# A change to a kernel

A Trainium2 kernel in raw Bass. Each change is traced through the code before it is run; then its result is given, and at the end why.

## The inputs

From the reference program:

~~~python
kernel_name = 'mk_lm_tower_d1_tok_ids1024_r4_e821d6'
~~~

The reference program's inputs, by name, type and shape:

~~~text
x: int32 [8, 512]
L0_tok_codebook: float32 [2048, 256]
L0_tok_W1: float32 [256, 1024]
L0_tok_b1: float32 [1024]
L0_tok_W2: float32 [1024, 256]
L0_tok_b2: float32 [256]
L0_attn_Wq: float32 [128, 1024]
L0_attn_Wk: float32 [128, 256]
L0_attn_Wv: float32 [128, 256]
L0_attn_Wo: float32 [1024, 256]
L0_attn_q_phase_angle: float32 [16]
L0_attn_alibi_log_slopes: float32 [16]
L0_ffn_U1: float32 [256, 64]
L0_ffn_V1: float32 [64, 1024]
L0_ffn_b1: float32 [1024]
L0_ffn_U2: float32 [1024, 64]
L0_ffn_V2: float32 [64, 256]
L0_ffn_b2: float32 [256]
~~~

## The kernel

This version passes the check below. Parts that the changes do not touch are left out, as marked.

~~~python
import concourse.bass as bass
from concourse import mybir
from contextlib import ExitStack
F32 = mybir.dt.float32
F32R = mybir.dt.float32r
I32 = mybir.dt.int32
U32 = mybir.dt.uint32
ALU = mybir.AluOpType
ACT = mybir.ActivationFunctionType
P = 128
ROWS, DIM, HID = 2048, 256, 1024
B, T = 8, 512
NT = T // P
HEADS, D, KVH = 16, 64, 4
REP = HEADS // KVH
PAIRS = HEADS // 2
RANK, FF = 64, 1024
KD = DIM // P
KH = HID // P
KF = FF // P
EPS = 1e-5
TRI = T * (NT + 1) // 2
ROW = DIM + P + KVH * D
MASKED = 1e30
LEAST_SLOPE = 1e-10
Q_AT = {3: 0, 0: 512, 2: 640, 1: 1024}
P_AT = {3: 0, 0: 513, 2: 642, 1: 1027}
K_AT = {0: 0, 1: 512, 3: 896, 2: 1024}
Q_ORDER = (3, 2, 0, 1)
SUM_AT = {q: n for n, q in enumerate(Q_ORDER)}
UNITS = ((3,), (2, 0), (1,))
UNIT_AT = {3: 0, 2: 0, 0: 384, 1: 0}
UNIT_DONE = (2, 6, 8)
PAIR_ORDER = [(q, e, u) for u in range(len(UNITS)) for e in range(2) for q in UNITS[u]]
PAIR_NO = {(q, e): n for n, (q, e, u) in enumerate(PAIR_ORDER)}
def lm_tower(nc, x, codebook, W1, b1, W2, b2, Wq, Wk, Wv, Wo, angle, log_slope, U1, V1, c1, U2, V2, c2, out):
    table = nc.dram_tensor("token_table", (ROWS, ROW), F32, kind="Internal").ap()
    early_rows = nc.dram_tensor("early_rows", (ROWS, DIM + P), F32, kind="Internal").ap()
    early_values = nc.dram_tensor("early_values", (ROWS, KVH * D), F32, kind="Internal").ap()
    with ExitStack() as ctx:
        def sem(name):
            return ctx.enter_context(nc.semaphore(name))
        def sb(name, shape, dt=F32):
            return ctx.enter_context(nc.sbuf_tensor(name, shape, dt))
# ... lines 45 to 68 left out
        ps = ctx.enter_context(nc.psum_tensor("ps", [P, 8 * 512], F32))
        def bank(n):
            return ps[:, n * 512:(n + 1) * 512]
# ... lines 72 to 75 left out
def token_table(nc, part, env):
    g = env
    bank, ident, causal, slope = g["bank"], g["ident"], g["causal"], g["slope"]
    def sem(name):
        return part.enter_context(nc.semaphore(name))
    def sb(name, shape, dt=F32):
        return part.enter_context(nc.sbuf_tensor(name, shape, dt))
    CH = 512
    NC = ROWS // CH
    STEPS = NC * KH
    BEHIND, HID_RING = 2, 4
# ... lines 87 to 122 left out
    def hid_bank(n):
        return bank(n % 2)
    def ct_bank(k):
        return bank(2 + k)
    def row_bank(t):
        return bank(4 + t)[:, 0:DIM]
    def twice(t, n):
        return t.rearrange("p (n d) -> p n d", n=n).unsqueeze(2).broadcast_to([P, n, 2, D])
    def w1_part(n):
        return n % KD, slice(n // KD * HID // 2, (n // KD + 1) * HID // 2)
# ... lines 133 to 140 left out
    TURN_AT, VALUES_AT = 6, 7
    with nc.Block() as block:
        @block.sync
        def _(sp):
            def load_rows(i):
                if i >= 2:
                    sp.wait_ge(ct_full, KD * (i - 1))
                sp.dma_start(rows[:, i % 2, :, :], g["codebook"][i * CH:(i + 1) * CH, :].rearrange("(t p) n -> p t n", p=P))\
                    .then_inc(rows_in[i % 2], 16)
# ... lines 150 to 178 left out
            def step(ins):
                steps[0] += 1
                ins.then_inc(pool_step, 1)
                pool.wait_ge(pool_step, steps[0])
# ... lines 183 to 216 left out
            def ct_highs(i):
                for k in range(KD):
                    act.wait_ge(ct_full, KD * i + k + 1)
                    if i >= 2:
                        act.wait_ge(hid_full, KH * (i - 1))
                    act.activation(ct_hi[:, i % 2, k, :], ct_bank(k), ACT.Copy).then_inc(ct_high, 1)
            def tok_highs(i):
                act.wait_ge(tok_full, i + 1)
                if i >= 1:
                    act.wait_ge(v_full, 2 * i)
                act.activation(tok_hi, ct_bank(0), ACT.Copy).then_inc(tok_high, 1)
            def keep_values(i):
                if i >= 1:
                    act.wait_ge(g["values_in"], 16 * i)
                    act.wait_ge(g["right_in"], 16 * i)
                for n in range(2):
                    act.wait_ge(v_full, 2 * i + n + 1)
                    act.activation(vals[:, 2 * n:2 * n + 2, :], ct_bank(1 - n).rearrange("p (t c) -> p t c", t=2),
                                   ACT.Copy).then_inc(v_kept, 1)
# ... lines 236 to 274 left out
        def _(dve):
            steps = [0]
            def step(ins):
                steps[0] += 1
                ins.then_inc(v_step, 1)
                dve.wait_ge(v_step, steps[0])
            def ct_lows(i):
                for k in range(KD):
                    dve.wait_ge(ct_high, KD * i + k + 1)
                    dve.tensor_tensor(ct_lo[:, i % 2, k, :], ct_bank(k), ct_hi[:, i % 2, k, :].bitcast(F32), ALU.subtract)\
                        .then_inc(ct_low, 1)
            def keep_rows(i):
                for n in range(2):
# ... lines 288 to 297 left out
                    dve.tensor_tensor(made[:, 2 * n:2 * n + 2, 0:DIM], both,
                                      b2_row[:, :].unsqueeze(1).broadcast_to([P, 2, DIM]), ALU.add).then_inc(row_kept, 1)
            def norm_front(i):
                dve.wait_ge(row_kept, 2 * i + 2)
                if i >= 1:
                    dve.wait_ge(guess_done, i)
                for t in range(NT):
                    ins = dve.bn_stats(row_stats[:, t, :], made[:, t, 0:DIM])
                step(ins)
                for t in range(NT):
                    ins = dve.bn_aggr(row_mv[:, t, :], row_stats[:, t, :])
                step(ins)
                dve.tensor_scalar(var[:, :], row_mv[:, :, 1], EPS, None, ALU.add).then_inc(var_done, 1)
            def norm_back(i):
                dve.wait_ge(guess_done, i + 1)
# ... lines 313 to 326 left out
            def tok_lows(i):
                dve.wait_ge(tok_high, i + 1)
                dve.tensor_tensor(tok_lo, ct_bank(0), tok_hi.bitcast(F32), ALU.subtract).then_inc(tok_low, 1)
# ... lines 330 to 343 left out
            for n in range(STEPS):
# ... lines 345 to 365 left out
                if n in halves:
# ... lines 367 to 369 left out
                    if n == 6:
                        low.then_inc(wv_low, 1)
                if n == 13:
                    dve.wait_ge(trig_out, 3)
# ... lines 374 to 402 left out
        def _(pe):
            def turn_rows(i):
                pe.wait_ge(rows_in[i % 2], 16 * (i // 2 + 1))
                if i >= 1:
                    pe.wait_ge(ct_low, KD * i)
                if i >= 3:
                    pe.wait_ge(v_kept, 2 * (i - 2))
                for k in range(KD):
                    for t in range(NT):
                        mm = pe.transpose(ct_bank(k)[:, t * P:(t + 1) * P], rows[:, i % 2, t, k * P:(k + 1) * P], ident[:, :])
                    mm.then_inc(ct_full, 1)
            def first_product(n):
# ... lines 415 to 420 left out
                for k in range(KD):
                    if n == 0 or n == KH // 2:
                        pe.wait_ge(w1_low, n // (KH // 2) * KD + k + 1)
                    pe.matmul(hid_bank(n), w1_hi[:, k, cols], ct_hi[:, i % 2, k, :], start=k == 0, stop=False)
# ... lines 425 to 443 left out
            def turn_tokens(i):
                pe.wait_ge(tok_normed, i + 1)
                pe.wait_ge(ct_low, KD * min(i + 3, NC))
                for t in range(NT):
                    mm = pe.transpose(ct_bank(0)[:, t * P:(t + 1) * P], tokens[t], ident[:, :])
                mm.then_inc(tok_full, 1)
            def make_values(i):
                pe.wait_ge(tok_low, i + 1)
                pe.wait_ge(wv_low, 1)
                for t in range(NT):
                    dst = ct_bank(1 - t // 2)[:, t % 2 * DIM:(t % 2 + 1) * DIM]
                    at = slice(t * P, (t + 1) * P)
                    pe.matmul(dst, tok_hi[:, at], wv_hi, start=True, stop=False)
                    pe.matmul(dst, tok_lo[:, at], wv_hi, start=False, stop=False)
                    mm = pe.matmul(dst, tok_hi[:, at], wv_lo, start=False, stop=True)
                    if t % 2 == 1:
                        mm.then_inc(v_full, 1)
# ... lines 461 to 468 left out
                    second_product(n - BEHIND)
                if KH <= n < STEPS and n % KH == TURN_AT:
                    turn_tokens(n // KH - 1)
                if KH <= n < STEPS and n % KH == VALUES_AT:
                    make_values(n // KH - 1)
            for n in range(30):
                pe.matmul(hid_bank(1), w1_hi[:, 0, 0:P], w1_hi[:, 0, 0:CH], start=True, stop=True)
ALL = B * HEADS
O_RING = 10
FF_RING = 4
ALL_PAIRS = ALL // 2
P_RING = 4
SLOTS = ALL_PAIRS + 2
def early(t):
    i, j = divmod(t, PAIRS)
    out = []
    if t + 1 < ALL_PAIRS:
        out.append(("q", t + 1, 0))
    if 1 <= i < B and j in (2, 3):
        out.append(("w", i - 1, 2 * (j - 2)))
    return out
def middle(t):
    i, j = divmod(t, PAIRS)
    return [({5: "y", 6: "u", 7: "d"}[j], i - 1, 0)] if 1 <= i < B and j in (5, 6, 7) else []
def late(t):
    i, j = divmod(t, PAIRS)
    out = []
    if t % 2 == 0 and t // 2 + 1 < ALL // REP:
        out.append(("k", t // 2 + 1, 0))
    if i + 1 < B and j == 3:
        out.append(("x", i + 1, 0))
    if 1 <= i < B:
        b = i - 1
        if j in (2, 3):
            out.append(("w", b, 2 * (j - 2) + 1))
        if j == 5:
            out.append(("y", b, 1))
        if j == 6:
            out += [("f", b, m) for m in range(4)]
            for m in (4, 6):
                out += [("g", b, m - 4), ("g", b, m - 3), ("f", b, m), ("f", b, m + 1)]
            out += [("g", b, m) for m in range(4, KF)]
        if j == 7:
            out.append(("d", b, 1))
    return out
def burst(t):
    return ("f", t // PAIRS - 1, 0) in late(t)
def layer(nc, part, env):
    g = env
    ident, causal, slope, bank, idx = g["ident"], g["causal"], g["slope"], g["bank"], g["idx"]
    def sem(name):
        return part.enter_context(nc.semaphore(name))
    def sb(name, shape, dt=F32):
        return part.enter_context(nc.sbuf_tensor(name, shape, dt))
# ... lines 523 to 542 left out
    turn_ps = g["ps"][:, 2 * 512:2 * 512 + TRI]
    o_bank, a_bank, c_bank = bank(5), bank(6), bank(7)
    y_bank = (c_bank, a_bank)
    rows_in, stored = sem("rows_in"), sem("stored")
    first_rows_in, first_values_in = sem("first_rows_in"), sem("first_values_in")
# ... lines 548 to 559 left out
    o_high, o_low = sem("o_high"), sem("o_low")
    w_full, h_added = sem("w_full"), sem("h_added")
    u_full, u_high, u_low = sem("u_full"), sem("u_high"), sem("u_low")
    ff_full, ff_made, ff_used = sem("ff_full"), sem("ff_made"), sem("ff_used")
    z_high, z_low = sem("z_high"), sem("z_low")
    d_full, d_added = sem("d_full"), sem("d_added")
    end_var, end_guess, end_xn = sem("end_var"), sem("end_guess"), sem("end_xn")
    end_y_full, end_y_high, end_y_low = sem("end_y_full"), sem("end_y_high"), sem("end_y_low")
    end_u_full, end_u_high, end_u_low = sem("end_u_full"), sem("end_u_high"), sem("end_u_low")
    end_f_full, end_f_made, end_g_full = sem("end_f_full"), sem("end_f_made"), sem("end_g_full")
    end_z_high, end_z_low, end_d_full, end_d_added = (sem("end_z_high"), sem("end_z_low"), sem("end_d_full"),
                                                      sem("end_d_added"))
    opening = [("x", 0, 0), ("k", 0, 0), ("q", 0, 0)]
    home = {("x", 0, 0): c_bank, ("q", 0, 0): bank(4)}
    every = [("k", 0, 0)] + [use for t in range(SLOTS) for use in early(t) + middle(t) + late(t)]
    def bank_of(kind, n, m):
        if (kind, n, m) in home:
            return home[kind, n, m]
        if kind in "qx" or (kind, m) in (("y", 1), ("f", 2), ("f", 6)) or kind == "k" and n % 2 == 0:
            return a_bank
        return c_bank
    before = {}
    for shared in (a_bank, c_bank):
        uses = [use for use in every if bank_of(*use) is shared and (use[0] not in "fg" or use[0] == "f" and use[2] in (2, 6)
                                                                    or use[0] == "g" and use[2] == 0)]
        before.update(zip(uses[1:], uses))
    emptied = {"q": lambda p, m: (q_low, p + 1), "k": lambda c, m: (k_low, c + 1),
               "x": lambda b, m: (x_low, b + 1),
               "w": lambda b, t: (h_added, NT * b + t + 1),
               "y": lambda b, k: (y_low, KD * b + k + 1), "u": lambda b, m: (u_low, b + 1),
               "f": lambda b, m: (ff_made, KF * b + m + 1),
               "g": lambda b, m: (z_low, b + 1), "d": lambda b, n: (d_added, 2 * b + n + 1)}
    def f_bank(n, m):
        return (bank(0), bank(1), a_bank, o_bank)[m % 4]
    def last_w(m):
        return bank(m)
    HALF = T // 2
    end_y = [g["ps"][:, a * 512:(a + 2) * 512].rearrange("p (k n) -> p k n", k=KD)[:, :, 0:HALF] for a in (6, 2)]
    end_u = [bank(4)[:, 0:HALF], bank(5)[:, 0:HALF]]
# ... lines 599 to 602 left out
    def cols(half):
        return slice(half * HALF, (half + 1) * HALF)
    def tiles(half):
        return slice(2 * half, 2 * half + 2)
    def end_ff(n):
        return ff[:, n % FF_RING, n // FF_RING % 2 * HALF:(n // FF_RING % 2 + 1) * HALF]
# ... lines 609 to 611 left out
    def value_bank(n):
        return bank(3 - n)
    with nc.Block() as block:
        @block.sync
        def _(sp):
# ... lines 617 to 621 left out
            for b in range(B - 1):
                sp.wait_ge(d_added, 2 * b + 2)
                sp.dma_start(g["out"][b:b + 1, :, :].rearrange("a (t p) n -> p (a t) n", p=P), h[:, b % 3, :, :])\
                    .then_inc(stored, 16)
# ... lines 626 to 632 left out
            def gather(b):
                if b >= 3:
                    pool.wait_ge(stored, 16 * (b - 2))
                if b == 1:
                    pool.wait_ge(g["left_in"], 16 * ROWS // T)
                    pool.wait_ge(g["right_in"], 16 * ROWS // T)
                for t in range(NT):
                    pool.indirect_dma_start(out=token_rows[:, b % 3, t, :], out_offset=None, in_=g["table"],
                                            in_offset=bass.IndirectOffsetOnAxis(ap=idx[:, b, t:t + 1].bitcast(U32), axis=0),
                                            bounds_check=ROWS - 1).then_inc(rows_in, 16)
            def root(name):
                pool.wait_ge(var_done, norm_no[name])
                pool.tensor_tensor(guess[:, :], var[:, :], minus_half[:, :], ALU.pow).then_inc(guess_done, 1)
            def normalize(t, u):
                pool.wait_ge(recip_done, len(UNITS) * t + u + 1)
                q = UNITS[u][0]
                for e in range(2):
                    s = 2 * t + e
                    at = probs[:, s % P_RING, P_AT[q]:P_AT[q] + P * (q + 1)]
                    ins = pool.tensor_scalar(at, at, recip[:, t % 2, e, SUM_AT[q]:SUM_AT[q] + 1], None, ALU.mult)
                    if u == len(UNITS) - 1:
                        ins.then_inc(normed, 1)
            def gather_first(columns, src, signal):
                for t in range(NT):
                    pool.indirect_dma_start(out=token_rows[:, 0, t, columns], out_offset=None, in_=src,
                                            in_offset=bass.IndirectOffsetOnAxis(ap=idx[:, 0, t:t + 1].bitcast(U32), axis=0),
                                            bounds_check=ROWS - 1).then_inc(signal, 16)
# ... lines 660 to 683 left out
        def _(act):
            def exps(t, u, heads=(0, 1)):
                for q, e, of in PAIR_ORDER:
                    if of == u and e in heads:
                        act.wait_ge(biased, 2 * NT * t + PAIR_NO[q, e] + 1)
                        ring, end = (2 * t + e) % P_RING, P_AT[q] + P * (q + 1)
                        at, least = probs[:, ring, P_AT[q]:end + 1], probs[:, ring, end:end + 1]
                        act.activation(at, at, ACT.Exp, bias=least, scale=-1.0,
                                       accum_out=sums[:, t % 2, e, SUM_AT[q]:SUM_AT[q] + 1]).then_inc(exped, 1)
            def move(s):
                act.wait_ge(turned, s + 1)
                if s >= 2:
                    act.wait_ge(valued, s - 1)
                act.activation(turned_sb[:, s % 2, :], turn_ps, ACT.Copy).then_inc(moved, 1)
            def high(kind, n, m):
                if kind == "q":
                    act.wait_ge(q_full, n + 1)
                    if n >= 2:
                        act.wait_ge(scored, len(UNITS) * (n - 1))
                    act.activation(q_hi[:, n % 2, :], bank_of("q", n, 0), ACT.Copy).then_inc(q_high, 1)
                if kind == "k":
                    act.wait_ge(k_full, n + 1)
                    if n >= 2:
                        act.wait_ge(scored, len(UNITS) * REP // 2 * (n - 1))
                    act.activation(k_hi[:, n % 2, :], bank_of("k", n, 0), ACT.Copy).then_inc(k_high, 1)
                if kind == "x":
                    act.wait_ge(x_full, n + 1)
                    act.activation(pos_hi[:, n % 2, :], bank_of("x", n, m), ACT.Copy).then_inc(x_high, 1)
                if kind == "y":
                    act.wait_ge(y_full, KD * n + m + 1)
                    if m == 0 and n >= 1:
                        act.wait_ge(d_full, 2 * n)
                    act.activation(y_hi[:, m, :], y_bank[m], ACT.Copy).then_inc(y_high, 1)
                if kind == "u":
                    act.wait_ge(u_full, n + 1)
                    act.activation(rank_both[:, :], c_bank, ACT.Copy).then_inc(u_high, 1)
                if kind == "f":
                    e = KF * n + m
                    act.wait_ge(ff_full, e + 1)
                    if e >= FF_RING:
                        act.wait_ge(ff_used, e - FF_RING + 1)
                    act.activation(ff[:, e % FF_RING, :], f_bank(n, m), ACT.Gelu_apprx_tanh, bias=g["c1_col"][:, m:m + 1])\
                        .then_inc(ff_made, 1)
                if kind == "g" and m == KF - 1:
                    act.wait_ge(ff_used, KF * (n + 1))
                    act.activation(z_hi, c_bank, ACT.Copy).then_inc(z_high, 1)
            def o_part(p):
                act.wait_ge(valued, 2 * p + 2)
                if p >= O_RING:
                    act.wait_ge(w_full, NT * ((p - O_RING) // PAIRS + 1))
                act.activation(o_hi[:, p % O_RING, :], o_bank, ACT.Copy).then_inc(o_high, 1)
            act.activation(spare[:, :], ident[:, 0:1], ACT.Exp)
# ... lines 736 to 738 left out
                act.wait_ge(last_full, n + 1)
                act.activation(vals[:, 2 * n:2 * n + 2, :], value_bank(n).rearrange("p (t c) -> p t c", t=2), ACT.Copy)\
                    .then_inc(last_kept, 1)
            for use in opening:
                high(*use)
            for t in range(SLOTS):
                if t < ALL_PAIRS:
                    exps(t, 0, (0,))
                if t >= 2:
                    move(2 * (t - 2) + 1)
                if t < ALL_PAIRS:
                    exps(t, 0, (1,))
                if t == ALL_PAIRS:
                    act.activation(spare[:, :], ident[:, 0:1], ACT.Gelu_apprx_tanh)
                for use in early(t):
                    high(*use)
                if t < ALL_PAIRS:
                    exps(t, 1)
                for use in middle(t):
                    high(*use)
                if t >= 2:
                    o_part(t - 2)
                if 1 <= t <= ALL_PAIRS:
                    move(2 * (t - 1))
                if t < ALL_PAIRS:
                    exps(t, 2)
                for use in late(t):
                    high(*use)
                    if use[0] == "f" and use[2] == KF - 1:
                        act.activation(spare[:, :], ident[:, 0:1], ACT.Exp)
            def y_part(half):
                act.wait_ge(end_y_full, half + 1)
                act.activation(y_hi[:, :, cols(half)], end_y[half], ACT.Copy).then_inc(end_y_high, 1)
            def u_part(half):
                act.wait_ge(end_u_full, half + 1)
                act.activation(rank_both[:, cols(half)], end_u[half], ACT.Copy).then_inc(end_u_high, 1)
            def gelus(half, first_m, end_m):
                for m in range(first_m, end_m):
                    n = KF * half + m
                    act.wait_ge(end_f_full, n + 1)
                    if n >= 2 * FF_RING:
                        act.wait_ge(end_g_full, (n - 2 * FF_RING) // 2 + 1)
                    act.activation(end_ff(n), end_f[n % 4], ACT.Gelu_apprx_tanh, bias=g["c1_col"][:, m:m + 1])\
                        .then_inc(end_f_made, 1)
            def z_part(half):
                act.wait_ge(end_g_full, KF // 2 * (half + 1))
                act.activation(z_hi[:, cols(half)], end_z_ps[half], ACT.Copy).then_inc(end_z_high, 1)
# ... lines 786 to 796 left out
        def _(dve):
            done = [0]
            def step(ins):
                done[0] += 1
                ins.then_inc(v_step, 1)
            def stepped():
                dve.wait_ge(v_step, done[0])
            def norm_front(name):
                stepped()
                for t in range(NT):
                    ins = dve.bn_aggr(mv[:, t, :], stats[:, t, :])
                step(ins)
                stepped()
                dve.tensor_scalar(var[:, :], mv[:, :, 1], EPS, None, ALU.add).then_inc(var_done, 1)
            def norm_root(name):
                dve.wait_ge(guess_done, norm_no[name])
                step(dve.tensor_tensor(tmp[:, :], guess[:, :], guess[:, :], ALU.mult))
                stepped()
                step(dve.tensor_tensor(tmp[:, :], tmp[:, :], var[:, :], ALU.mult))
                stepped()
                step(dve.tensor_scalar(tmp[:, :], tmp[:, :], -0.5, 1.5, ALU.mult, ALU.add))
                stepped()
                step(dve.tensor_tensor(guess[:, :], guess[:, :], tmp[:, :], ALU.mult))
            def norm_back(name):
                src = h[:, name[1] % 3, :, :]
                stepped()
                if name[1] >= 1:
                    dve.wait_ge(y_full, KD * name[1])
                for t in range(NT):
                    ins = dve.tensor_scalar(xn[:, t, :], src[:, t, :], mv[:, t, 0:1], guess[:, t:t + 1],
                                            ALU.subtract, ALU.mult)
                ins.then_inc(xn_done, 1)
            def minima(t, u):
                dve.wait_ge(scored, len(UNITS) * t + u + 1)
                for q, e, of in PAIR_ORDER:
                    if of == u:
                        s = 2 * t + e
                        if u == 0 and s >= P_RING:
                            dve.wait_ge(turned, s - P_RING + 1)
                        at = slice(Q_AT[q], Q_AT[q] + P * (q + 1))
                        start, end = P_AT[q], P_AT[q] + P * (q + 1)
                        dve.tensor_tensor_reduce(out=probs[:, s % P_RING, start:end],
                                                 in0=bank(e)[:, UNIT_AT[q]:UNIT_AT[q] + P * (q + 1)],
                                                 in1=causal[:, at], scale=slope[:, s % HEADS:s % HEADS + 1], scalar=3e38,
                                                 op0=ALU.add, op1=ALU.min,
                                                 accum_out=probs[:, s % P_RING, end:end + 1]).then_inc(biased, 1)
            def invert(t, u):
                dve.wait_ge(exped, 2 * NT * t + UNIT_DONE[u])
                of = slice(SUM_AT[UNITS[u][0]], SUM_AT[UNITS[u][-1]] + 1)
                dve.reciprocal(recip[:, t % 2, :, of], sums[:, t % 2, :, of]).then_inc(recip_done, 1)
            def after_minima(kind, n, m):
                return kind in "gyd" or kind == "k" and bank_of("k", n, m) is c_bank
            def normalize_first(t):
                dve.wait_ge(recip_done, len(UNITS) * t + 2)
                for e in range(2):
                    at = probs[:, (2 * t + e) % P_RING, P_AT[0]:P_AT[0] + P]
                    ins = dve.tensor_scalar(at, at, recip[:, t % 2, e, SUM_AT[0]:SUM_AT[0] + 1], None, ALU.mult)
                ins.then_inc(first_normed, 1)
            def low(kind, n, m):
                if kind == "q":
                    dve.wait_ge(q_high, n + 1)
                    dve.tensor_tensor(q_lo[:, n % 2, :], bank_of("q", n, 0), q_hi[:, n % 2, :].bitcast(F32), ALU.subtract)\
                        .then_inc(q_low, 1)
                if kind == "k":
                    dve.wait_ge(k_high, n + 1)
                    dve.tensor_tensor(k_lo[:, n % 2, :], bank_of("k", n, 0), k_hi[:, n % 2, :].bitcast(F32), ALU.subtract)\
                        .then_inc(k_low, 1)
                if kind == "x":
                    dve.wait_ge(x_high, n + 1)
                    dve.tensor_tensor(pos_lo[:, n % 2, :], bank_of("x", n, m), pos_hi[:, n % 2, :].bitcast(F32), ALU.subtract)\
                        .then_inc(x_low, 1)
                if kind == "w":
                    dve.wait_ge(w_full, NT * n + m + 1)
                    dve.tensor_tensor(h[:, n % 3, m, :], c_bank[:, 0:DIM], h[:, n % 3, m, :], ALU.add).then_inc(h_added, 1)
                    dve.wait_ge(h_added, NT * n + m + 1)
                    step(dve.bn_stats(stats[:, m, :], h[:, n % 3, m, :]))
                if kind == "y":
                    dve.wait_ge(y_high, KD * n + m + 1)
                    dve.tensor_tensor(y_lo[:, m, :], y_bank[m], y_hi[:, m, :].bitcast(F32), ALU.subtract).then_inc(y_low, 1)
                if kind == "u":
                    dve.wait_ge(u_high, n + 1)
                    dve.tensor_tensor(rank_both[D:P, :], c_bank[D:P, :], rank_both[D:P, :].bitcast(F32), ALU.subtract)\
                        .then_inc(u_low, 1)
                if kind == "g" and m == KF - 1:
                    dve.wait_ge(z_high, n + 1)
                    dve.tensor_tensor(z_lo, c_bank, z_hi.bitcast(F32), ALU.subtract).then_inc(z_low, 1)
                if kind == "d":
                    dve.wait_ge(c2_added, n + 1)
                    dve.wait_ge(d_full, 2 * n + m + 1)
                    two = h[:, n % 3, 2 * m:2 * m + 2, :]
                    dve.tensor_tensor(two, c_bank.rearrange("p (t n) -> p t n", t=2), two, ALU.add).then_inc(d_added, 1)
            def o_rest(p):
                dve.wait_ge(o_high, p + 1)
                dve.tensor_tensor(o_lo[:, p % O_RING, :], o_bank, o_hi[:, p % O_RING, :].bitcast(F32), ALU.subtract)\
                    .then_inc(o_low, 1)
            dve.wait_ge(tok_high, 1)
            dve.tensor_tensor(tok_lo, bank(2), tok_hi.bitcast(F32), ALU.subtract).then_inc(tok_low, 1)
            for use in opening:
                low(*use)
            for t in range(SLOTS):
                i, j = divmod(t, PAIRS)
                if t < ALL_PAIRS:
                    minima(t, 0)
                if 1 <= t <= ALL_PAIRS:
                    invert(t - 1, 2)
                for use in late(t - 1) if t >= 1 else []:
                    if after_minima(*use):
                        low(*use)
                if 1 <= i < B and j == 4:
                    norm_front(("y", i - 1))
                if 1 <= i < B and j == 5:
                    norm_back(("y", i - 1))
                for use in early(t):
                    if use[0] == "w":
                        low(*use)
                if t < ALL_PAIRS:
                    minima(t, 1)
                    invert(t, 0)
                for use in early(t):
                    if use[0] != "w":
                        low(*use)
                if t < ALL_PAIRS:
                    minima(t, 2)
                    invert(t, 1)
                    normalize_first(t)
                for use in middle(t):
                    low(*use)
                if t >= 2:
                    o_rest(t - 2)
                for use in late(t):
                    if not after_minima(*use):
                        low(*use)
                if 1 <= i < B and j == 4:
                    norm_root(("y", i - 1))
            def add_part(half):
                dve.wait_ge(w_full, NT * (B - 1) + 2 * half + 2)
                two = last_h[:, tiles(half), :]
                dve.tensor_tensor(two, last_w(half).rearrange("p (t n) -> p t n", t=2), two, ALU.add).then_inc(h_added, 2)
            def end_stats(half):
                dve.wait_ge(h_added, NT * (B - 1) + 2 * half + 2)
                for t in (2 * half, 2 * half + 1):
                    ins = dve.bn_stats(stats[:, t, :], last_h[:, t, :])
                step(ins)
            def end_variance(half):
                stepped()
                for t in (2 * half, 2 * half + 1):
                    ins = dve.bn_aggr(mv[:, t, :], stats[:, t, :])
                step(ins)
                stepped()
                dve.tensor_scalar(var[:, tiles(half)], mv[:, tiles(half), 1], EPS, None, ALU.add).then_inc(end_var, 1)
            def end_root(half):
                of = lambda t: t[:, tiles(half)]
                dve.wait_ge(end_guess, half + 1)
                step(dve.tensor_tensor(of(tmp), of(guess), of(guess), ALU.mult))
                stepped()
                step(dve.tensor_tensor(of(tmp), of(tmp), of(var), ALU.mult))
                stepped()
                step(dve.tensor_scalar(of(tmp), of(tmp), -0.5, 1.5, ALU.mult, ALU.add))
                stepped()
                step(dve.tensor_tensor(of(guess), of(guess), of(tmp), ALU.mult))
            def end_normed(half):
                stepped()
                for t in (2 * half, 2 * half + 1):
                    ins = dve.tensor_scalar(xn[:, t, :], last_h[:, t, :], mv[:, t, 0:1], guess[:, t:t + 1],
                                            ALU.subtract, ALU.mult)
                ins.then_inc(end_xn, 1)
            def y_rest(half):
                dve.wait_ge(end_y_high, half + 1)
                dve.tensor_tensor(y_lo[:, :, cols(half)], end_y[half], y_hi[:, :, cols(half)].bitcast(F32), ALU.subtract)\
                    .then_inc(end_y_low, 1)
            def u_rest(half):
                dve.wait_ge(end_u_high, half + 1)
                dve.tensor_tensor(rank_both[D:P, cols(half)], end_u[half][D:P, :], rank_both[D:P, cols(half)].bitcast(F32),
                                  ALU.subtract).then_inc(end_u_low, 1)
            def add_c2(half):
                dve.wait_ge(end_xn, half + 1)
                step(dve.tensor_tensor(last_h[:, tiles(half), :], last_h[:, tiles(half), :],
                                       g["c2_row"][:, :].unsqueeze(1).broadcast_to([P, 2, DIM]), ALU.add))
            def z_rest(half):
                dve.wait_ge(end_z_high, half + 1)
                dve.tensor_tensor(z_lo[:, cols(half)], end_z_ps[half], z_hi[:, cols(half)].bitcast(F32), ALU.subtract)\
                    .then_inc(end_z_low, 1)
            def add_d(half):
                stepped()
                dve.wait_ge(end_d_full, half + 1)
                two = last_h[:, tiles(half), :]
                dve.tensor_tensor(two, end_d[half].rearrange("p (t n) -> p t n", t=2), two, ALU.add)\
                    .then_inc(end_d_added, 1)
            add_part(0)
# ... lines 986 to 1006 left out
        def _(pe):
            def opened(use):
                if use in before:
                    kind, n, m = before[use]
                    over, count = emptied[kind](n, m)
                    pe.wait_ge(over, count)
            def three(dst, pairs, low_of_x=None):
                parts = [x for (wh, wl), (xh, xl) in pairs for x in ((wh, xh), (wl, xh), (wh, xl))]
                for n, (w, x) in enumerate(parts):
                    if low_of_x and n == len(parts) - 1:
                        pe.wait_ge(*low_of_x)
                    mm = pe.matmul(dst, w, x, start=n == 0, stop=n == len(parts) - 1)
                return mm
            def both(w, n):
                return w[:, n, :, :].rearrange("p a d -> p (a d)")
            def turn_rows(dst, src):
                for t in range(NT):
                    mm = pe.transpose(dst[:, t * P:(t + 1) * P], src[:, t, :], ident[:, :])
                return mm
            def last_products(t, pairs):
                tok = slice(t * P, (t + 1) * P)
                dst = last_w(t // 2)[:, (t % 2) * DIM:(t % 2 + 1) * DIM]
                for e in pairs:
                    slot = (PAIRS * (B - 1) + e) % O_RING
                    pe.matmul(dst, o_hi[:, slot, tok], g["wo_hi"][:, e, :], start=e == 0 and t % 2 == 0, stop=False,
                              skip_group_check=True)
                    pe.matmul(dst, o_lo[:, slot, tok], g["wo_hi"][:, e, :], start=False, stop=False, skip_group_check=True)
                    mm = pe.matmul(dst, o_hi[:, slot, tok], g["wo_lo"][:, e, :], start=False, stop=e == PAIRS - 1,
                                   skip_group_check=True)
                return mm
            def last_ahead(t, pairs=range(PAIRS - 2)):
                if t % 2 == 0 and pairs[0] == 0:
                    pe.wait_ge(biased, 2 * NT * ALL_PAIRS)
                pe.wait_ge(o_low, PAIRS * B - 2)
                last_products(t, pairs)
            def last_two(half):
                pe.wait_ge(o_low, PAIRS * B)
                last_products(2 * half, range(PAIRS - 2, PAIRS))
                last_products(2 * half + 1, range(PAIRS - 2, PAIRS)).then_inc(w_full, 2)
            def y_turned(half):
                pe.wait_ge(end_xn, half + 1)
                if half == 0:
                    pe.wait_ge(d_added, 2 * (B - 1))
                else:
                    pe.wait_ge(moved, ALL)
                for k in range(KD):
                    for t in range(2):
                        mm = pe.transpose(end_y[half][:, k, t * P:(t + 1) * P], xn[:, 2 * half + t, k * P:(k + 1) * P],
                                          ident[:, :])
                mm.then_inc(end_y_full, 1)
            def u_made(half):
                pe.wait_ge(end_y_low, half + 1)
                if half == 0:
                    pe.wait_ge(moved, ALL)
                else:
                    pe.wait_ge(o_low, PAIRS * B)
                at = cols(half)
                three(end_u[half], [((both(g["u1_hi"], k), both(g["u1_lo"], k)), (y_hi[:, k, at], y_lo[:, k, at]))
                                    for k in range(KD)]).then_inc(end_u_full, 1)
            def f_made(half, first_m, end_m):
                pe.wait_ge(end_u_low, half + 1)
                for m in range(first_m, end_m):
                    n = KF * half + m
                    if n == 0 or n == 3:
                        pe.wait_ge(h_added, NT * (B - 1) + (2 if n == 0 else 4))
                    if n >= 4:
                        pe.wait_ge(end_f_made, n - 3)
                    of_m = slice(m * P, (m + 1) * P)
                    pe.matmul(end_f[n % 4], g["v1_hi"][:, of_m], rank_both[:, cols(half)], start=True, stop=False)
                    pe.matmul(end_f[n % 4], g["v1_lo"][:, of_m], rank_both[:, cols(half)], start=False, stop=True)\
                        .then_inc(end_f_full, 1)
            def g_made(half, first_m, end_m):
                for m in range(first_m, end_m):
                    n = KF * half + m
                    if m % 2 == 0:
                        pe.wait_ge(end_f_made, n + 2)
                    to = slice(m % 2 * D, (m % 2 + 1) * D)
                    mm = pe.matmul(end_z_ps[half][to, :], g["u2"][:, m, :], end_ff(n), start=m < 2, stop=m >= KF - 2,
                                   skip_group_check=True, tile_position=(0, m % 2 * D))
                    if m % 2 == 1:
                        mm.then_inc(end_g_full, 1)
            def d_made(half):
                pe.wait_ge(end_z_low, half + 1)
                for t in range(2):
                    at = slice((2 * half + t) * P, (2 * half + t + 1) * P)
                    mm = three(end_d[half][:, t * DIM:(t + 1) * DIM],
                               [((z_hi[:, at], z_lo[:, at]), (g["v2_hi"][:, :], g["v2_lo"][:, :]))])
                mm.then_inc(end_d_full, 1)
            def filler(dst, count):
                for n in range(count):
                    pe.matmul(dst, g["v1_hi"][:, 0:P], g["v1_hi"][:, 0:T], start=True, stop=True)
            def product(kind, n, m):
                if kind == "f" and m < 2:
                    pe.wait_ge(biased, 2 * NT * (PAIRS * (n + 1) + 7))
                elif kind == "f" and m == 3:
                    pe.wait_ge(o_low, PAIRS * (n + 1) + 5)
                elif kind == "f" and m in (4, 5, 7):
                    pe.wait_ge(ff_made, KF * n + m - 3)
                elif kind != "g" or m == 0:
                    opened((kind, n, m))
                if kind == "q":
                    cols = slice(2 * n % HEADS * D, (2 * n % HEADS + 2) * D)
                    b = n // PAIRS
                    pe.wait_ge(x_high, b + 1)
                    three(bank_of("q", n, 0), [((g["wq_hi"][:, cols], g["wq_lo"][:, cols]), (pos_hi[:, b % 2, :], pos_lo[:, b % 2, :]))],
                          (x_low, b + 1))\
                        .then_inc(q_full, 1)
                if kind == "k":
                    b, c = divmod(n, KVH)
                    pe.wait_ge(x_high, b + 1)
                    three(bank_of("k", n, 0), [((both(g["wk_hi"], c), both(g["wk_lo"], c)), (pos_hi[:, b % 2, :], pos_lo[:, b % 2, :]))],
                          (x_low, b + 1))\
                        .then_inc(k_full, 1)
                if kind == "x":
                    if n == 0:
                        pe.wait_ge(first_rows_in, 16 * NT)
                    else:
                        pe.wait_ge(rows_in, 16 * NT * n)
                    turn_rows(bank_of("x", n, m), pos[:, n % 3, :, :]).then_inc(x_full, 1)
                if kind == "w":
                    pe.wait_ge(o_low, PAIRS * (n + 1))
                    tok = slice(m * P, (m + 1) * P)
                    three(c_bank[:, 0:DIM],
                          [((o_hi[:, (PAIRS * n + e) % O_RING, tok], o_lo[:, (PAIRS * n + e) % O_RING, tok]),
                            (g["wo_hi"][:, e, :], g["wo_lo"][:, e, :])) for e in range(PAIRS)]).then_inc(w_full, 1)
                if kind == "y":
                    pe.wait_ge(xn_done, norm_no["y", n])
                    turn_rows(y_bank[m], xn[:, :, m * P:(m + 1) * P]).then_inc(y_full, 1)
                if kind == "u":
                    pe.wait_ge(y_low, KD * (n + 1))
                    three(c_bank, [((both(g["u1_hi"], k), both(g["u1_lo"], k)), (y_hi[:, k, :], y_lo[:, k, :]))
                                   for k in range(KD)]).then_inc(u_full, 1)
                if kind == "f":
                    pe.wait_ge(u_low, n + 1)
                    cols = slice(m * P, (m + 1) * P)
                    dst = f_bank(n, m)
                    pe.matmul(dst, g["v1_hi"][:, cols], rank_both[:, :], start=True, stop=False)
                    pe.matmul(dst, g["v1_lo"][:, cols], rank_both[:, :], start=False, stop=True).then_inc(ff_full, 1)
                if kind == "g":
                    e = KF * n + m
                    pe.wait_ge(ff_made, e + 1)
                    half = slice(m % 2 * D, (m % 2 + 1) * D)
                    pe.matmul(c_bank[half, :], g["u2"][:, m, :], ff[:, e % FF_RING, :], start=m < 2, stop=m >= KF - 2,
                              skip_group_check=True, tile_position=(0, m % 2 * D)).then_inc(ff_used, 1)
                if kind == "d":
                    pe.wait_ge(z_low, n + 1)
                    for t in (2 * m, 2 * m + 1):
                        tok = slice(t * P, (t + 1) * P)
                        mm = three(c_bank[:, (t % 2) * DIM:(t % 2 + 1) * DIM],
                                   [((z_hi[:, tok], z_lo[:, tok]), (g["v2_hi"][:, :], g["v2_lo"][:, :]))])
                    mm.then_inc(d_full, 1)
            def scores(t, u):
                if u == 0:
                    pe.wait_ge(q_low, t + 1)
                    pe.wait_ge(k_low, t // 2 + 1)
                    if t >= 1:
                        pe.wait_ge(biased, 2 * NT * t)
                    if t >= 1 and burst(t - 1):
                        pe.wait_ge(ff_made, KF * (t // PAIRS - 1) + 6)
                else:
                    pe.wait_ge(biased, 2 * NT * t + UNIT_DONE[u - 1])
                slot = t // 2 % 2
                for q in UNITS[u]:
                    for n, (w, x) in enumerate(((q_hi, k_hi), (q_lo, k_hi), (q_hi, k_lo))):
                        for e in range(2):
                            rows = slice(e * D, (e + 1) * D)
                            mm = pe.matmul(bank(e)[:, UNIT_AT[q]:UNIT_AT[q] + P * (q + 1)], w[rows, t % 2, q * P:(q + 1) * P],
                                           x[rows, slot, 0:P * (q + 1)], start=n == 0, stop=n == 2, tile_position=(e * D, 0))
                mm.then_inc(scored, 1)
            def turn(s):
                pe.wait_ge(normed, s + 1)
                pe.wait_ge(first_normed, s // 2 + 1)
                if s >= 1:
                    pe.wait_ge(moved, s)
                else:
                    pe.wait_ge(last_kept, 2)
                for k in range(NT):
                    for q in range(k, NT):
                        mm = pe.transpose(turn_ps[:, K_AT[k] + P * (q - k):K_AT[k] + P * (q - k + 1)],
                                          probs[:, s % P_RING, P_AT[q] + P * k:P_AT[q] + P * (k + 1)], ident[:, :])
                mm.then_inc(turned, 1)
            def values(s, tiles):
# ... lines 1189 to 1198 left out
                for k in tiles:
                    for e in range(2):
                        rows = slice(e * D, (e + 1) * D)
                        mm = pe.matmul(o_bank[rows, P * k:T], v_rows[:, b % 3, k, n // REP * D:(n // REP + 1) * D],
                                       turned_sb[:, (s + e) % 2, K_AT[k]:K_AT[k] + T - P * k],
                                       start=k == 0, stop=k == NT - 1, skip_group_check=True, tile_position=(0, e * D))
# ... lines 1205 to 1253 left out
            last_two(1)
            pe.wait_ge(moved, ALL)
            filler(bank(4), 4)
            y_turned(0)
# ... lines 1258 to 1276 left out
_INS = ["x", "L0_tok_codebook", "L0_tok_W1", "L0_tok_b1", "L0_tok_W2", "L0_tok_b2", "L0_attn_Wq", "L0_attn_Wk",
        "L0_attn_Wv", "L0_attn_Wo", "L0_attn_q_phase_angle", "L0_attn_alibi_log_slopes", "L0_ffn_U1", "L0_ffn_V1",
        "L0_ffn_b1", "L0_ffn_U2", "L0_ffn_V2", "L0_ffn_b2"]
_OUT = ((B, T, DIM), "float32")
def kernel(**inputs):
# ... lines 1282 to 1287 left out
    for name in _INS:
        a = _np.ascontiguousarray(inputs[name])
        arrays[f"in_{name}_dram"] = a
        args.append(nc.dram_tensor(f"in_{name}_dram", a.shape, _mybir.dt.from_np(a.dtype), kind="ExternalInput").ap())
    shape, dtype = _OUT
    args.append(nc.dram_tensor("out_dram", shape, _mybir.dt.from_np(_np.dtype(dtype)), kind="ExternalOutput").ap())
# ... lines 1294 to 1297 left out
~~~

## The check

Each version is built for the chip and then run in the instruction-level simulator with its race detector on. The run must end, and the outputs must be finite and agree with the reference within bounds. A version can fail by a data race, a semaphore race, a deadlock, NaN or inf, wrong values, a read of memory that it has not written, or a refusal by the build. The simulator fills memory that was never written with NaN and refuses most reads of bytes that still belong to an earlier tile.

## Change 1, to the kernel above

~~~diff
--- before.py
+++ after.py
@@ -484,6 +484,8 @@
     out = []
     if t + 1 < ALL_PAIRS:
         out.append(("q", t + 1, 0))
+        if j == PAIRS - 1:
+            out.append(("k", (t + 1) // 2, 0))
     if 1 <= i < B and j in (2, 3):
         out.append(("w", i - 1, 2 * (j - 2)))
     return out
@@ -493,7 +495,7 @@
 def late(t):
     i, j = divmod(t, PAIRS)
     out = []
-    if t % 2 == 0 and t // 2 + 1 < ALL // REP:
+    if t % 2 == 0 and j != PAIRS - 2 and t // 2 + 1 < ALL // REP:
         out.append(("k", t // 2 + 1, 0))
     if i + 1 < B and j == 3:
         out.append(("x", i + 1, 0))
@@ -575,9 +577,11 @@
     def bank_of(kind, n, m):
         if (kind, n, m) in home:
             return home[kind, n, m]
-        if kind in "qx" or (kind, m) in (("y", 1), ("f", 2), ("f", 6)) or kind == "k" and n % 2 == 0:
-            return a_bank
-        return c_bank
+        if kind == "q":
+            return c_bank if n % PAIRS in (1, 7) else a_bank
+        if kind == "k":
+            return a_bank if n == 0 or n % KVH == 2 else c_bank
+        return a_bank if kind == "x" or (kind, m) in (("y", 1), ("f", 2), ("f", 6), ("d", 1)) else c_bank
     before = {}
     for shared in (a_bank, c_bank):
         uses = [use for use in every if bank_of(*use) is shared and (use[0] not in "fg" or use[0] == "f" and use[2] in (2, 6)
@@ -754,14 +758,14 @@
                     high(*use)
                 if t < ALL_PAIRS:
                     exps(t, 1)
+                if 1 <= t <= ALL_PAIRS:
+                    move(2 * (t - 1))
                 for use in middle(t):
                     high(*use)
+                if t < ALL_PAIRS:
+                    exps(t, 2)
                 if t >= 2:
                     o_part(t - 2)
-                if 1 <= t <= ALL_PAIRS:
-                    move(2 * (t - 1))
-                if t < ALL_PAIRS:
-                    exps(t, 2)
                 for use in late(t):
                     high(*use)
                     if use[0] == "f" and use[2] == KF - 1:
@@ -884,7 +888,8 @@
                     dve.wait_ge(c2_added, n + 1)
                     dve.wait_ge(d_full, 2 * n + m + 1)
                     two = h[:, n % 3, 2 * m:2 * m + 2, :]
-                    dve.tensor_tensor(two, c_bank.rearrange("p (t n) -> p t n", t=2), two, ALU.add).then_inc(d_added, 1)
+                    dve.tensor_tensor(two, bank_of(kind, n, m).rearrange("p (t n) -> p t n", t=2), two, ALU.add)\
+                        .then_inc(d_added, 1)
             def o_rest(p):
                 dve.wait_ge(o_high, p + 1)
                 dve.tensor_tensor(o_lo[:, p % O_RING, :], o_bank, o_hi[:, p % O_RING, :].bitcast(F32), ALU.subtract)\
@@ -917,10 +922,15 @@
                         low(*use)
                 if t < ALL_PAIRS:
                     minima(t, 2)
+                for use in middle(t):
+                    if use[0] != "y":
+                        low(*use)
+                if t < ALL_PAIRS:
                     invert(t, 1)
                     normalize_first(t)
                 for use in middle(t):
-                    low(*use)
+                    if use[0] == "y":
+                        low(*use)
                 if t >= 2:
                     o_rest(t - 2)
                 for use in late(t):
@@ -1152,7 +1162,7 @@
                     pe.wait_ge(z_low, n + 1)
                     for t in (2 * m, 2 * m + 1):
                         tok = slice(t * P, (t + 1) * P)
-                        mm = three(c_bank[:, (t % 2) * DIM:(t % 2 + 1) * DIM],
+                        mm = three(bank_of(kind, n, m)[:, (t % 2) * DIM:(t % 2 + 1) * DIM],
                                    [((z_hi[:, tok], z_lo[:, tok]), (g["v2_hi"][:, :], g["v2_lo"][:, :]))])
                     mm.then_inc(d_full, 1)
             def scores(t, u):
~~~

### Trace

1. Hunks in order.
- `early(t)`: at j==7 it adds `("k", (t+1)//2, 0)`.
- `late(t)`: the k use at j==6 is removed.
- `bank_of`: q with n%8 in (1,7) goes to c_bank (bank 7). k goes to a_bank (bank 6) only for n==0 or n%4==2. `("d",1)` goes to a_bank. y1, f2, f6 and x stay in a_bank.
- ACT loop: `move(2*(t-1))` now stands before the middle highs, and `exps(t,2)` before `o_part(t-2)`.
- DVE `low` for d reads `bank_of`.
- DVE loop: middle lows other than y run before `invert(t,1)` and `normalize_first(t)`.
- PE d product writes `bank_of`.

2. Is every k still made once and in order? For t=0,2,4, late gives k 1,2,3. Late(6) gives none, and early(7) gives (8)//2=4. For t=8,10,12: 5,6,7, and early(15) gives 8. At t=62 late would have given 32, which the old limit 128//4=32 already refused. At t=63, t+1<64 is false. The last is k 31 at late(60). The counts `k_low, n+1` stay valid.

3. Does k 4 come in time, and from live data? `scores(8,0)` waits k_low >= 5, and its producer is early(7). Its input is x 1, made at late(3). The product waits `x_high, b+1` with b=1, and x_low before the last part. The k_hi slot is 0, last held by k 2, which pairs 4 and 5 used. `high` waits scored >= 6*(4-1)=18, which is pairs 0..5. Closed by that wait.

4. Does DVE lower each k exactly once? k in c_bank now has n%4 in (0,1,3). k 1 and k 3 are late, so `after_minima` is true and they run at t+1. k 2 is in a_bank and runs at the end of late(t). k 4 is an early use, taken by `if use[0] != "w": low(*use)`, which has no `after_minima` filter. Nothing is lost or doubled.

5. First trip of the banks. c_bank initially holds x 0 through `home`, but `every` begins with k 0 and lists no x 0. The first c_bank entry is now q 1 from early(0), so `opened` gives it no wait, and its first part waits only x_high >= 1. Can q 1 overwrite c_bank while DVE reads it for pos_lo? k 0 is an earlier product on PE, and `three` waits `(x_low, 1)` before its last matmul. PE takes its waits in order, so q 1 follows DVE's read. a_bank: q 2 has k 0 in front and waits k_low >= 1. k 1 follows q 1 and waits q_low >= 2. Safe.

6. Middle trip, i=1, b=0, t=8..15, by `every`.
- c_bank: q 9 (early 8), k 5 (late 8), w0 and w1 (10), w2 and w3 (11), k 7 (late 12), y0 (middle 13), q 15 (early 14), u (middle 14), g0 (late 14), k 8 (early 15), d0 (middle 15), q 17 (early 16).
- a_bank: q 10, q 11, k 6, q 12, x 2, q 13, q 14, y1 (late 13), f2, f6, q 16 (early 15), d1 (late 15), q 18 (early 17).

Each waits for the last reader of its predecessor: q 15 waits y_low >= 1, u waits q_low >= 16, k 8 waits z_low >= 1, d0 waits k_low >= 9, q 17 waits d_added >= 1, f2 waits y_low >= 2, d1 waits q_low >= 17, q 18 waits d_added >= 2. Each low follows its high, so both ACT and DVE have left the bank. No bank conflict appears.

7. Do writer and readers name the same bank? q and k use `bank_of` in all three places. y uses `y_bank=(c_bank,a_bank)`, which agrees. u, w, g and z name c_bank, and `bank_of` still gives c for them. d1 is written by PE and read by DVE through `bank_of`; ACT does nothing for d. Each d half is a completed `three` group, so the second start=True clearing bits does not harm the first half's data, as the Trainium skill's PSUM page says only bits are cleared.

8. Can the new waits form a cycle? k 8 at early(15) waits z_low >= 1. DVE makes it after minima(15,0), before the early lows. PE must have issued scores(15,0) by then. The old early(14) q 15 waited on y1's low, which DVE also does after minima(14,0), so that PE placement already had to hold.

9. u at middle(14) waits q_low >= 16, and d0 waits k_low >= 9; DVE gives both after minima(t,1). This needs PE to issue scores(t,1) before the middle products. The PE loop lies in lines left out (1205 to 1253), so its order is not shown. Neither wait needs scores(t,2), because the early lows come before minima(t,2). No printed line shows a cycle.

10. ACT: move(2t-2) before the middle highs. At t=14 move(26) waits turned >= 27 and valued >= 25. turn(26) needs normed 27 and first_normed 14, both from pair 13; recip_done comes from invert(13,2) after minima(14,0). Could PE hold turn(26) behind something that needs u_high? f4 waits ff_made from ACT's late highs, which already stood after move(26), so turn(26) precedes f4. f0 waits u_low, and its place relative to the turn is unseen. The u product itself needs only earlier lows. Nothing printed makes a loop.

11. ACT: exps(t,2) before o_part(t-2). exps needs minima(t,2). The old DVE order had `o_rest(t-2)` after minima(t,2), so PE could never have needed that o_low before scores(t,2). f3 waits o_low >= 13, and late(14) highs still follow o_part(12). Values of pair t-1 need move(2t-1), in the next ACT trip. Closed.

12. DVE: low(u) before invert(t,1). It waits u_high, whose ACT position is after exps(t,1) and move(2t-2) but before exps(t,2); none of them needs invert(t,1). low(d,0) waits d_full and c2_added. c2_added comes from Pool in left-out lines 660 to 683. Were that addition queued behind normalize(t,1) of the same t, it would block; this is unseen. y lows keep their old place.

13. Last trip. d (6,1) from late(63) sits in bank 6. DVE reads it at t=64 through `late(t-1)`. `y_turned(0)` writes banks 6 and 7 after d_added >= 14, which covers both halves. Fillers in left-out lines cannot be judged.

14. Weighing: no fault is found in the printed code. The riskiest new access is q 1 writing c_bank with no `before` entry, closed by k 0's `(x_low, 1)` wait. Next are the same-slot waits of u and d0, where the unseen PE order leaves a small deadlock risk. The forecast is a pass.

Verdict before the run: it passes the check (chance of passing: 82 in 100).

### Result

The version passed the check.

## Why change 1 passed

A near version deadlocked:

~~~text
DeadlockException: Deadlock detected!
simulate(): machine quiescent with 44 timeline(s) still parked — deadlock:
  core 0 I-12993: parked on SemWait { wait: SyncWait { sync_type: semaphore, id: 166, ant_name: Some("x_high"), wait_mode: sem_ge_imm, wait_value: Some(9), wait_reg: None }, receive_overhead_ns: 29 }
  core 0 I-13012: 
~~~

From that version to this one:

~~~diff
--- before.py
+++ after.py
@@ -496,5 +496,5 @@
     i, j = divmod(t, PAIRS)
     out = []
-    if t % 2 == 0 and j != PAIRS - 2:
+    if t % 2 == 0 and j != PAIRS - 2 and t // 2 + 1 < ALL // REP:
         out.append(("k", t // 2 + 1, 0))
     if i + 1 < B and j == 3:
~~~

The change rewrites the line that places the k products, and the loops still run past the last pair: `SLOTS = ALL_PAIRS + 2` gives t up to 65, with pairs ending at 63. The limit `t // 2 + 1 < ALL // REP` stops k at 31.

The new `j != PAIRS - 2` looks like a replacement for that limit, since it alone refuses k 32 at t=62 (j=6). It does not cover t=64, where j=0 and the use would be `("k", 33, 0)`. The near version dropped the limit. In `product`, k 33 takes b = 33 // 4 = 8 and runs `pe.wait_ge(x_high, b + 1)`, a wait for 9. Only x 0 to x 7 are made (`i + 1 < B`), so `x_high` ends at 8. The message shows a wait on `x_high` for 9. It names no engine, but among the printed lines only k 33 asks for 9, since no q 64 exists.

The other risk, the reshuffled banks, is held by `before`, which is built from the same `every` and `bank_of`; q 1, now the first c_bank use in `every`, has no entry there, and k 0's wait on `(x_low, 1)` covers it. PE and DVE both reach the moved d half through `bank_of`. The rule comes from the code and the message: a wait above the total of all increments never ends.

On a chip. No chip run of this version is shown, and a pass in the simulator leaves that open.

The trace in hindsight. The forecast was right. Steps 5 to 7 carried the bank argument; their orders and counts recount correctly, for example d0 waiting k_low >= 9 and q 18 waiting d_added >= 2. Step 2 counted k right up to 31 but tested the kept limit only at t=62, where the new j condition refuses k 32 as well. It did not run t=64, the one trip where the limit alone refuses a k, so the near version's fault went unseen. Steps 8, 9, 10 and 12 rested partly on left-out PE and Pool lines. The pass settles their doubts about a hang in the simulator: the PE order around u and d0, the place of f0, and `c2_added`.

To carry over. When a schedule function's guard is rewritten, evaluate it over every trip of the loops that call it, including drain trips after the last work item, and compare each resulting wait with the total its producers ever reach.
